# A change to a kernel

A Trainium2 kernel in raw Bass. Each change is traced through the code before it is run; then its result is given, and at the end why.

## The inputs

From the reference program:

~~~python
kernel_name = 'mk_gnn_resnorm_d2_gnn_r8_118ed0'
~~~

The reference program's inputs, by name, type and shape:

~~~text
x: float32 [6250, 256]
src: int32 [106250]
dst: int32 [106250]
edge_weight: float32 [106250]
edge_weight_n2: float32 [106250]
L0_gnn_gamma: float32 [256]
L0_gnn_beta: float32 [256]
L0_gnn_W_in: float32 [256, 256]
L0_gnn_b_in: float32 [256]
L0_gnn_W_out: float32 [256, 256]
L0_gnn_b_out: float32 [256]
L0_gnn_W_x2i: float32 [512, 512]
L0_gnn_b_x2i: float32 [512]
L0_gnn_W_h2h: float32 [256, 512]
L1_gnn_weight: float32 [256, 256]
L1_gnn_bias: float32 [256]
~~~

## The kernel

This version passes the check below. Parts that the changes do not touch are left out, as marked.

~~~python
import concourse.bass as bass
import concourse.mybir as mybir
from contextlib import ExitStack
P = 128
N, D, E = 6250, 256, 106250
NT = -(-N // P)
NTP = NT + 1
FULL = N // P
TAIL = N - FULL * P
CPG = 4
GE = CPG * P
NG = -(-(E // GE + NT) // 8) * 8
NG_PLAIN = -(-(-(-E // GE)) // 8) * 8
NC = NG * CPG
UR = 256
# ... lines 16 to 18 left out
MW = 260
# ... lines 20 to 34 left out
    def __init__(self, engine, semaphore, base=0):
        self.engine, self.semaphore, self.base, self.n = engine, semaphore, base, 0
# ... lines 37 to 45 left out
def over_tiles(engine, step, after=0, lag=1, turn=2):
    peeled = -(-lag // turn)
    for t in range(turn * peeled):
        step(t, t % turn)
    with engine.Fori(peeled, FULL // turn) as i:
        for s in range(turn):
            step(turn * i + s, s)
    for t in range(FULL, FULL + 1 + after):
        step(t, t % turn)
def gnn_program(nc, x, src, dst, edge_weight, edge_weight_n2, gamma, beta, w_in, b_in, w_out, b_out,
                w_x2i, b_x2i, w_h2h, w_l1, b_l1, out):
    ctx = ExitStack()
    with ctx:
        def sb(name, shape, dt=F32):
            return ctx.enter_context(nc.sbuf_tensor(name, shape, dt))
        def dram(name, shape, dt=F32):
            return nc.dram_tensor(name, shape, dt, kind="Internal").ap()
        class Semaphores(dict):
            def __missing__(self, name):
                self[name] = ctx.enter_context(nc.semaphore(name))
                return self[name]
        S = Semaphores()
# ... lines 68 to 76 left out
        work = sb("work", [P, max(6 * NC + 4096, RING * CPG * MW + 4 * GE + RING * 4 * MW)])
# ... lines 78 to 88 left out
        def part_c(k, n=1):
            return flat_c[:, k * NC:(k + n) * NC]
        raw_si, raw_di = area(0, [NC], I32), area(NC, [NC], I32)
        raw_place = area(0, [NC])
        raw = [area((2 + k) * NC, [NC]) for k in range(4)]
        win, mask, scan, rank, half_win, half_unit, upper_half, win_b = (part_c(k) for k in range(8))
        mask_i, scan_i = mask.bitcast(I32), scan.bitcast(I32)
        rec = part_c(8, 4).rearrange("p (c k) -> p c k", k=4)
        reload = part_c(8, 4).rearrange("p (h q k) -> p h q k", h=2, k=4)
        rec_put = sb("rec_put", [P, RING, 4])
        columns = sb("columns", [P, 4 * D + 7 * NC])
        wio = columns[:, 0:4 * D].rearrange("p (k n) -> p k n", k=2)
        slot_f, src_f, place = (columns[:, 4 * D + k * NC:4 * D + (k + 1) * NC] for k in range(3))
        slot, src_id = slot_f.bitcast(I32), src_f.bitcast(I32)
        carried = columns[:, 4 * D + 3 * NC:4 * D + 7 * NC].rearrange("p (c k) -> p c k", k=RW)
        back = columns[:, 0:4 * NU].rearrange("p (c k) -> p c k", k=2)
        wx = sb("wx", [P, 4, 2 * D])
        wh = sb("wh", [P, 2, 2 * D])
        back_id = wh[:, :, :].rearrange("p k n -> p (k n)").bitcast(I32)[:, 0:2 * NU]
        w1 = sb("w1", [P, 2, D])
        gamma_b, beta_b, b1_b = sb("gamma_b", [P, D]), sb("beta_b", [P, D]), sb("b1_b", [P, D])
        bias_b = sb("bias_b", [P, 4 * D])
        bio_b, bx_b = bias_b[:, 0:2 * D], bias_b[:, 2 * D:4 * D]
        mean_b, scale_b = sb("mean_b", [P, D]), sb("scale_b", [P, D])
        eps_c = sb("eps_c", [P, 1])
        dev = sb("dev", [P, 2])
        ident, ones, upper = sb("ident", [P, P]), sb("ones", [P, P]), sb("upper", [P, P])
        iota = sb("iota", [P, P])
        iota_w = sb("iota_w", [P, NTP])
        iota_u = flat_c[:, 12 * NC:12 * NC + NU]
        pcol = sb("pcol", [P, 1])
        cnt, ends, starts = sb("cnt", [P, NTP]), sb("ends", [P, NTP]), sb("starts", [P, NTP])
        alig, aligi = sb("alig", [P, NTP]), sb("aligi", [P, NTP], I32)
        basew, diag = sb("basew", [P, NTP]), sb("diag", [P, NTP])
        endcol = sb("endcol", [P, 1])
        dlow, dhigh = sb("dlow", [P, 2]), sb("dhigh", [P, 2])
        dlowi, dwini = sb("dlowi", [P, 2], I32), sb("dwini", [P, 2], I32)
        wide, widest = sb("wide", [P, 2]), sb("widest", [P, 1])
        flag = sb("flag", [1, 1], I32)
        low_tab = sb("low_tab", [1, NG], I32)
        low_two = sb("low_two", [1, NG // 2], I32)
        four_wins = sb("four_wins", [1, NU // 4], I32)
        wins_f = sb("wins_f", [1, NU // 4])
        pair_row = sb("pair_row", [1, NU // 2], I32)
        fill_row, flat_row = sb("fill_row", [1, NTP], I32), sb("flat_row", [1, 1], I32)
        zeros = sb("zeros", [P, UR // P, MW])
        stage = sb("stage", [P, RING, CPG], I32)
        bn6, mv, rstd = sb("bn6", [P, 2, 6]), sb("mv", [P, 4, 2]), sb("rstd", [P, 4, 1])
        mv_all, rstd_all = sb("mv_all", [P, NT, 2]), sb("rstd_all", [P, NT])
        big = area(0, [RING, CPG, MW])
        hot_at = RING * CPG * MW
        hot = area(hot_at, [2, CPG, P])
        hot_b = [area(hot_at + 1024 + k * GE, [CPG, P]) for k in range(2)] + [v.rearrange("p (a b) -> p a b", b=P) for v in (bio_b, bx_b)]
        hot_w = area(hot_at + 1024, [2, CPG, P])
        tab = area(hot_at + 2048, [2, D])
        place_b = area(hot_at + 2560, [2, GE])
        extra = hot_at + 3584
        cx, cg, ct = (area(extra + a, [n]) for a, n in ((0, D), (D, 3 * D), (4 * D, D)))
        pair = area(hot_at + 2048, [RING, 4, MW])
        gates_in = columns[:, 8 * D:8 * D + GATES * 4 * D].rearrange("p (k n) -> p k n", k=GATES)
        ub, gb = area(2048, [2, 2 * D]), area(3072, [2, 2 * D])
        st = area(hot_at, [2, 4, P])
        node_rows = area(hot_at + 2048, [2, D])
        result = area(3072, [4, D])
        xn, hn = area(hot_at + 1024, [2, D]), area(hot_at + 1536, [2, D])
        shifted = area(hot_at + 1024, [2, 2 * D])
        mean_t = area(hot_at + 2048, [2, P])
        last_hot = [hot[:, k, :, :] for k in range(2)] + [area(hot_at + 2304 + k * GE, [CPG, P]) for k in range(LAST_HOTS - 2)]
        last_rows = [big[:, k, :, 0:D] for k in range(RING)] + [area(hot_at + 2304 + (LAST_HOTS - 2) * GE, [CPG, D])] + [
            columns[:, 4 * NU + k * CPG * D:4 * NU + (k + 1) * CPG * D].rearrange("p (j d) -> p j d", d=D)
            for k in range(LAST_ROWS - RING - 1)]
        xs, xt = area(6 * NC, [RING, 2 * D]), area(6 * NC + 3904, [D])
        shift_t, bio_t, w_t = area(6 * NC + 2048, [2, P]), area(6 * NC + 2304, [4, P]), area(6 * NC + 2880, [8, P])
        const_row = xs[0:1, 2:4, :]
        in_sums = node_a[:, :, :].rearrange("p t d -> p (t d)").rearrange("p (k n) -> p k n", k=2)
        low_tiles = NTP // 2
        in_w_row = flat_c[0:1, low_tiles * MW:low_tiles * MW + NTP * P]
        in_w = sb("in_w", [P, NT])
        const_b = area(0, [2, 2 * D])
        def hot_flat(h):
# ... lines 169 to 175 stand in the diff
            return v.rearrange("(o n) -> o n", o=1)
        PLAIN, ALL = NG_PLAIN // RING, NG // RING
        PAIRS = NU // 2
        PAIRS_T = PAIRS // (PLAIN - FIRST)
        PACKED = NTP // 2
        LOW_BITS, WIN_BITS = 13, 6
        RANKED = 1 + (PACKED + 1) // 2
        BASES_T = 6
        BACK_TURNS = NU // (2 * RING)
        LAST = BACK_TURNS * RING
        LOADS_W = 11 * 16
        STATS = FULL // 2 + 1
        SUMMED = FULL // (2 * RING)
        SQUARED = SUMMED + 1 + FULL // 4
        SHIFTS = SQUARED + 5
        XPAIRS = FULL // 2
        X_SHIFT = 1 + XPAIRS // RING
        PREP = RANKED + 1
        block = ctx.enter_context(nc.Block())
        @block.sync
        def _(sp):
            sp.wait_ge(S["pads_set"], 1)
            full2 = (E - P * GE) // GE
            for a, to in ((src, raw_si), (dst, raw_di), (edge_weight, raw[2]), (edge_weight_n2, raw[3])):
                v = to.rearrange("p (h q) -> p h q", h=2)
                for s, d in ((a[0:P * GE].rearrange("(g q) -> g q", q=GE), v[:, 0, :]),
                             (a[P * GE:(P + full2) * GE].rearrange("(g q) -> g q", q=GE), v[0:full2, 1, :])):
                    sp.dma_start(d, s).then_inc(S["edges_loaded"], 16)
            sp.wait_ge(S["flagged"], 1)
            general = nc.sync.value_load(flag[0:1, 0:1], min_val=0, max_val=1)
            with sp.If(general):
                sp.wait_ge(S["re_empty"], 1)
                for g in range(NG // 16):
                    sp.dma_start(records[g * 16 * GE:(g + 1) * 16 * GE, :].rearrange("(p q) k -> p (q k)", p=P),
                                 rec[:, 0:16 * GE // P, :].rearrange("p q k -> p (q k)")).then_inc(S["re_cleared"], 16)
                sp.wait_ge(S["re_put"], 16 * NC)
                rv = records.rearrange("(h g q) k -> h g (q k)", h=2, q=GE)
                for hh in range(2):
                    sp.dma_start(reload[:, hh, :, :].rearrange("p q k -> p (q k)"), rv[hh]).then_inc(S["re_loaded"], 16)
            sp.wait_ge(S["lows"], 1)
            sp.dma_start(group_row.rearrange("(h g) -> g h", h=2), dlowi[:, :],
                         allow_slow_non_contiguous=True).then_inc(S["low_tabs"], 16)
            sp.dma_start(place_row.rearrange("(h g q) -> g h q", h=2, q=GE),
                         raw_place.rearrange("p (h q) -> p h q", h=2)).then_inc(S["places_stored"], 16)
            sp.wait_ge(S["low_tabs"], 16)
            sp.dma_start(low_tab[:, :], row_view(group_row)).then_inc(S["low_tabs"], 16)
            sp.wait_ge(S["places_stored"], 16)
            sp.wait_ge(S["low_tabs"], 32)
            sp.sem_inc(S["raw_read"], 1)
            def x_load(q, s):
                sp.dma_start(xs[:, s, :].rearrange("p (t d) -> p t d", t=2),
                             x[2 * q * P:(2 * q + 2) * P, :].rearrange("(t p) d -> p t d", p=P)).then_inc(S[f"xs_loaded{s}"], 16)
            sp.dma_start(xt[0:TAIL, :], x[FULL * P:N, :]).then_inc(S["xt_loaded"], 16)
            for q in range(XPAIRS):
                need(sp, S["x_used"], q - RING + 1)
                x_load(q, q % RING)
            for q in range(XPAIRS):
                need(sp, S["x_used"], XPAIRS - RING + q + 1 if q < RING else 0)
                need(sp, S["x_sq_used"], q - RING + 1)
                x_load(q, q % RING)
            sp.wait_ge(S["rows_ready"], 1)
            for w in range(NTP):
                r = nc.sync.value_load(fill_row[0:1, w:w + 1], min_val=0, max_val=NU * UR)
                sp.dma_start(messages[bass.ds(r, UR), :].rearrange("(p j) c -> p j c", p=P), zeros[:, :, :]).then_inc(S["zero_rows"], 16)
            sp.wait_ge(S["const_made"], 1)
            sp.dma_start(const_rows.rearrange("(o k) n -> o (k n)", o=1), const_row.rearrange("p k n -> p (k n)")).then_inc(S["const_moved"], 16)
            sp.wait_ge(S["const_moved"], 16)
            sp.wait_ge(S["prep_mm"], 4)
            sp.dma_start(cx, x[0:P, :]).then_inc(S["cx_loaded"], 16)
            def out_loads(g, s):
                need(sp, S["out_mm"], g - 1)
                r = nc.sync.value_load(low_tab[0:1, bass.ds(g, 1)], min_val=0, max_val=N - P)
                sp.dma_start(tab[:, s % 2, :], x[bass.ds(r, P), :]).then_inc(S[f"out_load{s % 2}"], 16)
                sp.dma_start(place_b[:, s % 2, :],
                             row_view(place_row[bass.ds(g * GE, GE)]).broadcast_to([P, GE])).then_inc(S[f"out_load{s % 2}"], 16)
            def out_turn(i):
                for s in range(RING):
                    out_loads(RING * i + s, s)
                    if s == 2 and is_tile(i):
                        sp.wait_ge(S["c_h"], i + 1)
# ... lines 256 to 298 left out
            sp.dma_start(const_b.rearrange("p k n -> p (k n)"),
                         const_rows.rearrange("(o k) n -> o (k n)", o=1).broadcast_to([P, 4 * D])).then_inc(S["const_moved"], 16)
# ... lines 301 to 329 left out
        def _(pool):
# ... lines 331 to 337 left out
            nc.gpsimd.memset(zeros[:, :, :], 0.0)
# ... lines 339 to 342 left out
            nc.gpsimd.iota(iota_w[:, :], [[1, NTP]], base=0, channel_multiplier=0,
# ... lines 344 to 346 left out
            with pool.If(general):
                pool.wait_ge(S["re_cleared"], 16 * (NG // 16))
                with pool.Fori(0, NC // RING) as i:
# ... lines 350 to 387 left out
            def x_and_new(t, s):
# ... lines 389 to 393 left out
                nc.gpsimd.tensor_tensor(xn[:, s % 2, :], new, gates_in[:, s % GATES, 3 * D:4 * D], ALU.add).then_inc(S["xn_made"], 1)
                y = tile_of(node_c, t)
                pool.wait_ge(S["hn_made"], t + 1)
                nc.gpsimd.tensor_tensor(y, hn[:, s % 2, :], gb[:, s % 2, 0:D], ALU.mult).then_inc(S["e_m"], 1)
# ... lines 398 to 400 left out
                nc.gpsimd.tensor_tensor(y, y, xn[:, s % 2, :], ALU.add).then_inc(S["e_y"], 1)
# ... lines 402 to 416 left out
        def _(act):
# ... lines 418 to 425 left out
            for d, s in ((wio[:, :, 0:D], w_in.rearrange("(k p) n -> p k n", p=P)),
# ... lines 427 to 430 left out
                         (gamma_b[:, :], row_view(gamma).broadcast_to([P, D])),
                         (beta_b[:, :], row_view(beta).broadcast_to([P, D])),
                         (bio_b[:, 0:D], row_view(b_in).broadcast_to([P, D])),
                         (bio_b[:, D:2 * D], row_view(b_out).broadcast_to([P, D])),
                         (bx_b, row_view(b_x2i).broadcast_to([P, 2 * D])),
                         (b1_b[:, :], row_view(b_l1).broadcast_to([P, D]))):
# ... lines 437 to 520 left out
            def gates_step(t, s):
# ... lines 522 to 531 left out
                if is_tile(t - 3):
# ... lines 533 to 537 left out
                    nc.scalar.activation(in_sums[:, :, bass.ds((t - 3) * P, P)], halves(zeros[:, 0, 0:D]), ACT.Copy).then_inc(S["in_cleared"], 1)
# ... lines 539 to 579 left out
        def _(pe):
# ... lines 581 to 650 left out
            nc.tensor.matmul(ps[7][:, 0:NU], ones[0:NT, :], mask[0:NT, 0:NU], start=True, stop=True).then_inc(S["place_sums"], 1)
# ... lines 652 to 831 left out
        def _(dve):
# ... lines 833 to 844 left out
            def mean_of(to, sums, n=N):
                link(V.tensor_scalar(to[:, :], sums[:, 0:D], 1.0 / n, None, ALU.mult))
                link(V.scalar_tensor_tensor(to[:, :], sums[:, D:2 * D], 1.0 / n, to[:, :], ALU.mult, ALU.add))
# ... lines 848 to 860 left out
            with dve.If(general):
# ... lines 862 to 868 left out
                for n in range(8):
                    k, hh = n // 2, n % 2
                    dve.wait_ge(S["re_turned"], n + 1)
                    o = rec[:, hh * NC // 2:(hh + 1) * NC // 2, k].rearrange("p (g j) -> p g j", j=CPG)
# ... lines 873 to 878 left out
                V.tensor_copy(win, mask_i)
                sub(V.tensor_copy(win_b, scan_i))
                sub(V.tensor_scalar(win_b, win_b, float(NT), None, ALU.is_equal))
                sub(V.tensor_tensor(win, win, win_b, ALU.add))
                sub(V.memset(rank, 0.0))
                with dve.Fori(0, NTP) as w:
                    chain = Chain(dve, S["re_count"], w * 4)
                    chain(V.tensor_scalar(mask, win, iota_w[:, bass.ds(w, 1)], None, ALU.is_equal))
                    chain(V.tensor_tensor_scan(scan, mask, mask, 0.0, ALU.add, ALU.max))
                    V.tensor_copy(cnt[:, bass.ds(w, 1)], scan[:, NC - 1:NC])
                    chain(V.tensor_tensor(mask, scan, mask, ALU.mult))
                    chain(V.tensor_tensor(rank, rank, mask, ALU.add))
# ... lines 891 to 894 left out
                sub(V.tensor_scalar(alig[:, :], aligi[:, :], float(GE), None, ALU.add))
                sub(V.tensor_tensor_scan(ends[:, :], alig[:, :], alig[:, :], 0.0, ALU.add, ALU.max))
                sub(V.tensor_tensor(starts[:, :], ends[:, :], alig[:, :], ALU.subtract))
                sub(V.scalar_tensor_tensor(basew[:, :], starts[:, :], -1.0, ps[6][:, 0:NTP], ALU.add, ALU.add))
                with dve.Fori(0, NTP) as w:
                    chain = Chain(dve, S["re_base"], w * 2)
                    chain(V.tensor_scalar(mask, win, iota_w[:, bass.ds(w, 1)], basew[:, bass.ds(w, 1)], ALU.is_equal, ALU.mult))
                    chain(V.tensor_tensor(rank, rank, mask, ALU.add))
                def hand(i):
# ... lines 904 to 906 left out
                    V.tensor_copy(stage[:, :, 0], rank[:, bass.ds(i * RING, RING)]).then_inc(S["re_handed"], 1)
# ... lines 908 to 910 left out
                with dve.Fori(1, NC // RING) as i:
# ... lines 912 to 936 left out
            for n in range(10):
                k, hh = n // 2, n % 2
                dve.wait_ge(S["columns_turned"], n + 1)
                c = slice(hh * NC // 2, (hh + 1) * NC // 2)
# ... lines 941 to 952 left out
            V.tensor_copy(win, mask_i)
            link(V.tensor_copy(carried[:, :, 2], scan_i))
            V.memset(rank, 0.0)
            link(V.tensor_scalar(upper_half, win, float(PACKED), None, ALU.is_ge))
            link(V.scalar_tensor_tensor(half_win, upper_half, -float(PACKED), win, ALU.mult, ALU.add))
            link(V.tensor_scalar(half_unit, upper_half, 4095.0, 1.0, ALU.mult, ALU.add))
# ... lines 959 to 961 left out
            def x_shift(i, s):
                def run():
                    dve.wait_ge(S[f"xs_loaded{s}"], 16 * (i - X_SHIFT + XPAIRS // RING + 1))
                    mean = mean_b[:, :].rearrange("p (o d) -> p o d", o=1).broadcast_to([P, 2, D])
                    v = xs[:, s, :].rearrange("p (t d) -> p t d", t=2)
                    V.tensor_tensor(v, v, mean, ALU.subtract).then_inc(S["x_shifted"], 1)
                return run
            def x_shift_last():
                dve.wait_ge(S["x_sq_used"], XPAIRS - RING + 1)
                V.tensor_tensor(xs[0:TAIL, 0, 0:D], xt[0:TAIL, :], mean_b[0:TAIL, :], ALU.subtract).then_inc(S["x_shifted"], 1)
            def x_variance():
                dve.wait_ge(S["x_sq_used"], XPAIRS + 1)
                mean_of(scale_b, ps[1])
                dve.sem_inc(S["x_var"], 1)
            def x_affine():
                dve.wait_ge(S["x_var"], 2)
                link(V.reciprocal(scale_b[:, :], scale_b[:, :]))
                dve.wait_ge(S["weights"], LOADS_W)
                link(V.tensor_tensor(scale_b[:, :], scale_b[:, :], gamma_b[:, :], ALU.mult))
                link(V.tensor_tensor(mean_b[:, :], mean_b[:, :], scale_b[:, :], ALU.mult))
                link(V.tensor_tensor(mean_b[:, :], beta_b[:, :], mean_b[:, :], ALU.subtract))
                dve.sem_inc(S["x_var"], 1)
            def keep_affine():
                dve.wait_ge(S["affine_turned"], 1)
                V.tensor_copy(dev[:, :], ps[0][:, 0:D].rearrange("p (k n) -> p k n", k=2)[:, :, 0])
                link(V.tensor_copy(shift_t, halves(ps[0][:, D:2 * D])))
                dve.sem_inc(S["affine_kept"], 1)
            def add_biases():
                dve.wait_ge(S["prep_mm"], 1)
                V.tensor_tensor(bio_b, bio_b, ps[1][:, :], ALU.add)
                V.tensor_tensor(bx_b, bx_b, ps[2][:, :], ALU.add)
                for k in range(2):
                    last = V.tensor_scalar(wh[:, k, :], wh[:, k, :], dev[:, k:k + 1], None, ALU.mult)
                link(last)
                dve.sem_inc(S["biases"], 1)
            def scale_product(c):
                dve.wait_ge(S["prep_mm"], 3 + c)
                for k in range(2):
                    last = V.tensor_scalar(wx[:, 2 * c + k, :], ps[1 + 2 * k][:, :], dev[:, k:k + 1], None, ALU.mult)
                link(last)
                dve.sem_inc(S["w_scaled"], 1)
            def hot_in(g, s):
                need(dve, S["in_mm"], g - 1)
                V.tensor_tensor(hot[:, s % 2, :, :], iota[:, :].rearrange("p (o n) -> p o n", o=1).broadcast_to([P, CPG, P]),
                                place[:, bass.ds(g * CPG, CPG)].rearrange("p (c o) -> p c o", o=1).broadcast_to([P, CPG, P]),
                                ALU.is_equal).then_inc(S["in_hot"], 1)
            def two_lows(i, s):
                v = V.value_load(low_two[0:1, bass.ds(2 * i + s // 2, 1)], min_val=0, max_val=((N - P) << LOW_BITS) + N - P)
                return [(v & ((1 << LOW_BITS) - 1)).with_bounds(min_val=0, max_val=N - P),
                        (v >> LOW_BITS).with_bounds(min_val=0, max_val=N - P)]
            def add_in(g, s, low):
                dve.wait_ge(S["in_mm"], g + 1)
                need(dve, S["in_added"], g)
                o = in_sums[:, :, bass.ds(low, P)]
                V.tensor_tensor(o, o, halves(ps[4 + s % 2][:, 0:D]), ALU.add).then_inc(S["in_added"], 1)
            def in_turn(i, beside=(), first=False, last=False):
                for s in range(RING):
                    g = RING * i + s
                    hot_in(g, s)
                    steps = beside[s::RING]
                    for step in steps[:1]:
                        step()
                    if s == 0 and not first:
                        lows = two_lows(i - 1, 2)
                    elif s % 2:
                        lows = two_lows(i, s - 1)
                    if not (first and s == 0):
                        add_in(g - 1, (s - 1) % RING, lows[(s - 1) % 2])
                        if not (last and s > 0):
                            dve.sem_inc(S["may"], 1)
                            stage_in(g + RING - 1, (s - 1) % RING)
                    for step in steps[1:]:
                        step()
            def in_start(lo):
                dve.sem_inc(S["may"], 1)
                for s in range(RING):
                    stage_in(lo * RING + s, s)
            def in_end(hi):
                add_in(hi * RING - 1, RING - 1, two_lows(hi - 1, 2)[1])
            def rank_steps(k):
                def step(n, do):
                    def run():
                        dve.wait_ge(S["rank_chain"], k * 4 + n + 1)
                        do().then_inc(S["rank_chain"], 1)
# ... lines 1046 to 1066 stand in the diff
                return [steps[b * n + a] for a in range(n) for b in range(RING)]
            dve.sem_inc(S["rank_chain"], 1)
            dve.wait_ge(S["low_tabs"], 32)
            lows = low_tab[:, :].rearrange("p (n u) -> p n u", u=2)
            link(V.tensor_scalar(low_two[:, :], lows[:, :, 1], LOW_BITS, None, ALU.logical_shift_left))
            link(V.tensor_tensor(low_two[:, :], low_two[:, :], lows[:, :, 0], ALU.bitwise_or))
            in_turn(0, first=True)
            with dve.Fori(1, X_SHIFT) as i:
                in_turn(i, in_order(rank_steps(2 * i - 2) + rank_steps(2 * i - 1)))
            x_mean()
            with dve.Fori(X_SHIFT, RANKED - 1) as i:
                ranks = rank_steps(2 * i - 2) + rank_steps(2 * i - 1)
                in_turn(i, in_order([step for s in range(RING) for step in ranks[2 * s:2 * s + 2] + [x_shift(i, s)]]))
            x_shift_last()
            in_turn(RANKED - 1, in_order(rank_steps(PACKED - 1)))
            x_variance()
            dve.wait_ge(S["rank_chain"], 4 * PACKED + 1)
            V.tensor_copy(mask_i, rank)
            link(V.tensor_copy(aligi[:, 0:PACKED], cnt[:, 0:PACKED]))
            V.tensor_scalar(scan_i, mask_i, 12, None, ALU.logical_shift_right)
            V.tensor_scalar(aligi[:, PACKED:NTP], aligi[:, 0:PACKED], 12, None, ALU.logical_shift_right)
            link(V.tensor_scalar(aligi[:, 0:PACKED], aligi[:, 0:PACKED], 4095, None, ALU.bitwise_and))
            link(V.tensor_scalar(mask_i, mask_i, 4095, None, ALU.bitwise_and))
            V.tensor_copy(cnt[:, :], aligi[:, :])
            V.tensor_copy(rank, mask_i)
            link(V.tensor_copy(half_unit, scan_i))
            dve.sem_inc(S["counted"], 1)
            link(V.tensor_tensor(half_unit, half_unit, rank, ALU.subtract))
            link(V.tensor_tensor(half_unit, half_unit, upper_half, ALU.mult))
            link(V.tensor_tensor(rank, rank, half_unit, ALU.add))
            dve.wait_ge(S["place_sums"], 1)
            link(V.tensor_copy(aligi[:, :], ps[7][:, 0:NTP]))
            link(V.tensor_scalar(aligi[:, :], aligi[:, :], ~(UR - 1), None, ALU.bitwise_and))
            link(V.tensor_scalar(alig[:, :], aligi[:, :], float(UR), None, ALU.add))
            link(V.tensor_tensor_scan(ends[:, :], alig[:, :], alig[:, :], 0.0, ALU.add, ALU.max))
            link(V.tensor_tensor(starts[:, :], ends[:, :], alig[:, :], ALU.subtract))
            link(V.scalar_tensor_tensor(basew[:, :], starts[:, :], -1.0, ps[6][:, 0:NTP], ALU.add, ALU.add))
            link(V.tensor_tensor(diag[:, :], ends[:, :], ident[:, 0:NTP], ALU.mult))
            link(V.tensor_reduce(endcol[:, :], diag[:, :], AX.X, ALU.add))
            link(V.tensor_scalar(mask[:, 0:NU], iota_u, endcol[:, :], None, ALU.is_ge))
            dve.sem_inc(S["counted"], 1)
            link(V.tensor_scalar(starts[:, :], ends[:, :], float(-UR), None, ALU.add))
            V.tensor_copy(fill_row[:, 0:NT], starts[0:1, 0:NT])
            V.tensor_copy(fill_row[:, NT:NTP], ends[0:1, NT - 1:NT])
            link(V.tensor_copy(flat_row[:, :], starts[0:1, NT - 1:NT]))
            link(V.tensor_scalar(flat_row[:, :], flat_row[:, :], ~(2 * UR - 1), None, ALU.bitwise_and))
            link(V.tensor_copy(starts[0:1, 0:1], flat_row[:, :]))
            V.tensor_scalar(pair_row[:, :], iota_u[0:1, :].rearrange("p (q u) -> p q u", u=2)[:, :, 0], starts[0:1, 0:1],
                            None, ALU.min)
            dve.wait_ge(S["place_sums"], 2)
            wins = ps[7][0:1, 0:NU].rearrange("p (n u) -> p n u", u=4)
            link(V.tensor_copy(wins_f[:, :], wins[:, :, 3]))
            for u in (2, 1, 0):
                link(V.scalar_tensor_tensor(wins_f[:, :], wins_f[:, :], float(1 << WIN_BITS), wins[:, :, u], ALU.mult, ALU.add))
            link(V.tensor_copy(four_wins[:, :], wins_f[:, :]))
            dve.sem_inc(S["rows_ready"], 1)
            dve.sem_inc(S["base_chain"], 1)
            prep = {PREP: x_affine, PREP + 1: keep_affine, PREP + 2: add_biases, PREP + 4: lambda: scale_product(0), PREP + 5: lambda: scale_product(1)}
            for i in range(RANKED, FIRST - 1):
                if i in prep:
                    prep[i]()
                in_turn(i, in_order([step for n in range(BASES_T) for step in base_steps((i - RANKED) * BASES_T + n)]))
            in_turn(FIRST - 1, in_order([step for w in range((FIRST - 1 - RANKED) * BASES_T, NTP) for step in base_steps(w)]),
                    last=True)
            in_end(FIRST)
            dve.wait_ge(S["in_added"], RING * FIRST)
            dve.wait_ge(S["base_chain"], 2 * NTP + 1)
            link(V.tensor_copy(slot, rank))
            dve.sem_inc(S["slots_ready"], 1)
            link(V.memset(in_w_row, 0.0))
            def add_weights(g, h, low):
                dve.wait_ge(S["w_mm"], g + 1)
                need(dve, S["w_added"], g)
                o = in_w_row[:, bass.ds(low, P)]
                V.tensor_tensor(o, o, ps[4 + h][0:1, 0:P], ALU.add).then_inc(S["w_added"], 1)
            def out_turn(i, tiles):
                for s in range(RING):
                    g, h = RING * i + s, s % 2
                    dve.wait_ge(S[f"out_load{h}"], (2 * i + s // 2 + 1) * 32)
                    need(dve, S["out_mm"], g - 1)
                    V.tensor_scalar(hot_flat(h)[:, 0:GE], place_b[:, h, :], pcol[:, :], None, ALU.is_equal).then_inc(S["out_hot"], 1)
# ... lines 1148 to 1152 left out
                    V.tensor_tensor(hot_w[:, h, :, :], iota[:, :].rearrange("p (o n) -> p o n", o=1).broadcast_to([P, CPG, P]),
                                    place[:, bass.ds(g * CPG, CPG)].rearrange("p (c o) -> p c o", o=1).broadcast_to([P, CPG, P]),
                                    ALU.is_equal).then_inc(S["w_hot"], 1)
# ... lines 1156 to 1159 left out
                    if s == 0 and tiles:
# ... lines 1161 to 1164 left out
                        chain(V.tensor_tensor(row, cx, scale_b[:, :], ALU.mult))
                        V.tensor_tensor(row, row, mean_b[:, :], ALU.add).then_inc(S["c_h"], 1)
                    if s == 2 and tiles:
                        dve.wait_ge(S["c_mm"], i + 1)
                        V.tensor_tensor(cg[:, 0:2 * D], ps[7][:, :], bx_b, ALU.add).then_inc(S["c_sum"], 1)
# ... lines 1170 to 1191 left out
            def hot_back(q, k, n):
                dve.wait_ge(S[f"back_load{k}"], 16 * n)
                need(dve, S["back_mm"], 2 * (q - RING + 1))
                V.tensor_tensor(hot_b[k], iota[:, :].rearrange("p (o n) -> p o n", o=1).broadcast_to([P, CPG, P]),
                                pair[:, k, :, D + 2:D + 3].broadcast_to([P, CPG, P]), ALU.is_equal).then_inc(S["back_hot"], 1)
# ... lines 1197 to 1199 left out
            def add_back(q, k, u, w):
# ... lines 1201 to 1203 left out
                V.tensor_tensor(o, o, ps[2 * (k % 2) + u][:, 0:SUMS], ALU.add).then_inc(S["back_added"], 1)
# ... lines 1205 to 1259 left out
            def gates_step(t, s):
                r = 1 - s
                if is_tile(t - 1):
# ... lines 1263 to 1267 left out
                    chain(V.scalar_tensor_tensor(u, const_b[:, 0, :], in_w[:, bass.ds(t - 1, 1)], ps[2 + r][:, :], ALU.mult, ALU.add))
                    chain(V.scalar_tensor_tensor(u, const_b[:, 1, :], node_c[:, bass.ds(t - 1, 1), D], u, ALU.mult, ALU.add))
                    b = (now[0][1] - 1 if now[0] else t - 1) % GATES
                    dve.wait_ge(S[f"gates_load{b}"], gates_loads(t))
                    V.tensor_tensor(u, u, gates_in[:, b, 0:2 * D], ALU.add).then_inc(S["gate_sums"], 1)
                if is_tile(t - 4):
                    stats(tile_of(node_c, t - 4), t - 4, s)
                if is_tile(t - 5):
                    dve.wait_ge(S["e_mv"], t - 4)
                    V.tensor_scalar(mv_all[:, bass.ds(t - 5, 1), :].rearrange("p a d -> p (a d)"), mv[:, r, :], 0.0, None,
                                    ALU.add).then_inc(S["mv_kept"], 1)
# ... lines 1279 to 1285 left out
            def normalise(t):
                V.tensor_scalar(tile_of(node_c, t), tile_of(node_c, t), mv_all[:, bass.ds(t, 1), 0], rstd_all[:, bass.ds(t, 1)],
                                ALU.subtract, ALU.mult).then_inc(S["x1_made"], 1)
# ... lines 1289 to 1341 left out
            def shift_pair(k, s):
                need(dve, S["x1_sq_used"], k - 1)
                mean = mean_b[:, :].rearrange("p (o d) -> p o d", o=1).broadcast_to([P, 2, D])
# ... lines 1345 to 1354 left out
            def inverse_deviation():
                dve.wait_ge(S["d_var"], 2)
                link(V.tensor_scalar(scale_b[:, :], scale_b[:, :], 1e-4, None, ALU.add))
                link(V.reciprocal(scale_b[:, :], scale_b[:, :]))
                dve.sem_inc(S["d_var"], 1)
            def scale_weights():
                dve.wait_ge(S["d_turned"], 1)
                V.tensor_scalar(mean_t, halves(ps[6][:, 0:D]), -1.0, None, ALU.mult)
                link(V.tensor_copy(dev[:, :], ps[7][:, 0:D].rearrange("p (k n) -> p k n", k=2)[:, :, 0]))
                for k in range(2):
                    last = V.tensor_scalar(w1[:, k, :], w1[:, k, :], dev[:, k:k + 1], None, ALU.mult)
# ... lines 1366 to 1370 left out
            def add_shift(t, n):
                bias = b1_b[:, :].rearrange("p (o d) -> p o d", o=1).broadcast_to([P, n, D])
                o = node_c[:, bass.ds(t, n), 0:D]
                V.tensor_tensor(o, o, bias, ALU.add).then_inc(S["x1_biased"], 1)
                dve.wait_ge(S["x1_biased"], 3 * (t // 2 if isinstance(t, int) else now[0] - SHIFTS) + 1)
                for u in range(n):
                    o = tile_of(node_c, t + u)
                    V.scalar_tensor_tensor(o, mean_b[:, :], node_c[:, bass.ds(t + u, 1), D + 1], o, ALU.mult, ALU.add).then_inc(S["x1_biased"], 1)
            def hot_second(g):
                need(dve, S["second_mm"], g - LAST_HOTS + 1)
                for j in range(CPG):
                    last = V.tensor_scalar(last_hot[g % LAST_HOTS][:, j, :], iota[:, :], back[:, g * CPG + j:g * CPG + j + 1, 1],
                                           back[:, g * CPG + j:g * CPG + j + 1, 0], ALU.is_equal, ALU.mult)
                last.then_inc(S["second_hot"], 1)
            def add_second(g, wins):
                dve.wait_ge(S["second_mm"], g + 1)
                for k, w in enumerate(wins):
                    need(dve, S["second_adds"], g * 2 + k)
                    last = V.tensor_tensor(tile_of(node_a, w), tile_of(node_a, w), ps[g % LAST_HOTS][:, k * D:(k + 1) * D], ALU.add)
# ... lines 1390 to 1435 left out
            def second_step(t, s):
# ... lines 1437 to 1440 left out
                if is_tile(t - 1):
                    y = tile_of(node_c, t - 1)
                    dve.wait_ge(S["e_mm"], NT + t)
                    V.tensor_tensor(y, y, ps[2 + r][:, 0:D], ALU.add).then_inc(S["e_y"], 1)
                if is_tile(t - 2):
                    stats(tile_of(node_c, t - 2), NT + t - 2, two % 2)
                if is_tile(t - 4):
                    need(dve, S[f"result_stored{s}"], 16 * ((t - 4) // 4) if isinstance(t, int) else 16 * (now[0] - 1))
                    dve.wait_ge(S["l_rstd"], t - 3)
                    V.tensor_scalar(result[:, s, :], tile_of(node_c, t - 4), mv[:, s, 0:1], rstd[:, s, :],
                                    ALU.subtract, ALU.mult).then_inc(S["result"], 1)
# ... lines 1452 to 1482 left out
~~~

## The check

Each version is built for the chip and then run in the instruction-level simulator with its race detector on. The run must end, and the outputs must be finite and agree with the reference within bounds. A version can fail by a data race, a semaphore race, a deadlock, NaN or inf, wrong values, a read of memory that it has not written, or a refusal by the build. The simulator fills memory that was never written with NaN and refuses most reads of bytes that still belong to an earlier tile. The race detector takes semaphore waits and drains, with what follows from them, as order. Queue order serves between TensorE's matmuls and transposes, except in the row-tile case below; on another engine it does not order a compute instruction's write after an earlier compute instruction's read, whatever the distance. It also counts as data races, when nothing orders them, two engines on one PSUM bank and 32-partition quadrant, reads included; two matmuls from different row tiles of one tiling mode into one bank and quadrant; and two Pool instructions in which different Q7 cores both read or both write the same 16 partitions, the cores being counted from each operand's start partition. A wait on an engine's compute instruction covers its earlier compute instructions. Most reads of SBUF or PSUM bytes last written under another tensor's name are refused, padding included.

## Change 1, to the kernel above

~~~diff
--- before.py
+++ after.py
@@ -169,7 +169,11 @@
             return hot[:, h, :, :].rearrange("p a b -> p (a b)")
         def halves(v):
             return v.rearrange("p (k n) -> p k n", k=2)
-        ps = [ctx.enter_context(nc.psum_tensor(f"ps{i}", [P, 2 * D], F32)) for i in range(8)]
+        def bank(name, n=1):
+            return ctx.enter_context(nc.psum_tensor(name, [P, n * 2 * D], F32))
+        ps, two_banks = [bank(f"ps{i}") for i in range(6)], bank("ps67", 2)
+        ps += [two_banks[:, k * 2 * D:(k + 1) * 2 * D] for k in range(2)]
+        picked = two_banks[:, 0:NC]
         def tile_of(table, t, d=D):
             return table[:, bass.ds(t, 1), 0:d].rearrange("p o d -> p (o d)")
         def row_view(v):
@@ -1046,21 +1050,21 @@
                     return run
                 def pick():
                     V.tensor_scalar(cnt[:, bass.ds(k, 1)], scan[:, NC - 1:NC], 0.0, None, ALU.add)
-                    return V.scalar_tensor_tensor(mask, half_win, iota_w[:, bass.ds(k, 1)], scan, ALU.is_equal, ALU.mult)
-                return [step(0, lambda: V.scalar_tensor_tensor(mask, half_win, iota_w[:, bass.ds(k, 1)], half_unit,
+                    return V.scalar_tensor_tensor(picked, half_win, iota_w[:, bass.ds(k, 1)], scan, ALU.is_equal, ALU.mult)
+                return [step(0, lambda: V.scalar_tensor_tensor(picked, half_win, iota_w[:, bass.ds(k, 1)], half_unit,
                                                                ALU.is_equal, ALU.mult)),
-                        step(1, lambda: V.tensor_tensor_scan(scan, mask, mask, 0.0, ALU.add, ALU.max)),
+                        step(1, lambda: V.tensor_tensor_scan(scan, picked, zeros[:, 0, 0:1].broadcast_to([P, NC]), 0.0, ALU.add, ALU.max)),
                         step(2, pick),
-                        step(3, lambda: V.tensor_tensor(rank, rank, mask, ALU.add))]
+                        step(3, lambda: V.tensor_tensor(rank, rank, picked, ALU.add))]
             def base_steps(w):
                 def step(n, do):
                     def run():
                         dve.wait_ge(S["base_chain"], w * 2 + n + 1)
                         do().then_inc(S["base_chain"], 1)
                     return run
-                return [step(0, lambda: V.tensor_scalar(mask, win, iota_w[:, bass.ds(w, 1)], basew[:, bass.ds(w, 1)],
+                return [step(0, lambda: V.tensor_scalar(picked, win, iota_w[:, bass.ds(w, 1)], basew[:, bass.ds(w, 1)],
                                                         ALU.is_equal, ALU.mult)),
-                        step(1, lambda: V.tensor_tensor(rank, rank, mask, ALU.add))]
+                        step(1, lambda: V.tensor_tensor(rank, rank, picked, ALU.add))]
             def in_order(steps):
                 n = -(-len(steps) // RING)
                 steps = steps + [lambda: None] * (n * RING - len(steps))
~~~

### Trace

1. The diff, hunk by hunk.
 - Allocation: `ps` was eight tensors of [P, 512] fp32. It becomes six, plus one tensor `ps67` of [P, 1024]; `ps[6]` and `ps[7]` are views of its halves, and `picked = two_banks[:, 0:NC]`.
 - `rank_steps`: the temporary `mask` (SBUF) becomes `picked` (PSUM) in steps 0, 1, 2 and 3. The scan's second tensor becomes a broadcast of `zeros[:, 0, 0:1]`.
 - `base_steps`: `mask` becomes `picked` in both steps. Semaphores and counts are unchanged.

2. Sizes. E // GE = 106250 // 512 = 207 and NT = 49, so their sum is 256, a multiple of 8. NG = 256, NC = 1024. `picked` covers 1024 fp32 = 4096 bytes, which is exactly both banks of `ps67`. Six banks and two make eight, or 16 KiB per partition, the whole of PSUM. `ps[7]` starts 512 * 4 = 2048 bytes in, at a bank boundary, so `ps[7][:, 0:NU]` still stays in one bank. `ps[6][:, 0:NTP]` slices a view instead of a tensor; the kernel already slices views in this way, as with `wio[:, :, 0:D]` over `columns`.

3. Are the operands legal? Step 0 reads `half_win` and `half_unit` from SBUF and writes fp32 to PSUM. Step 1 reads `picked` from PSUM and `zeros` from SBUF, and writes `scan` in SBUF. Step 2 reads `half_win` and `scan`, both SBUF. Step 3 reads `rank` (SBUF) and `picked`. The Trainium skill (PSUM) allows VectorE one tensor input from PSUM and says that a second one reads as zeros. Every instruction here has at most one, and the scan's old form `mask, mask` is just what the zeros replace. Writes are 4 bytes wide. An operand spanning two banks is covered by the skill's advanced details for reads; the one-bank limit is stated for matmul outputs.

4. Does the scan keep its values? Before, the state was max(state + m, m), with m one of 0, 1 or 4096. The state is never negative, so the max returned state + m. Now it is max(state + m, 0), again state + m. Column trip: state 0, m 4096 gives 4096; next m 0 gives 4096; next m 1 gives 4097. The last column holds the total, at most 1024 * 4096 = 2^22, exact in fp32. `cnt` still takes `scan[:, NC - 1:NC]`.

5. Who writes `zeros` before the scan reads it? Pool does, by `nc.gpsimd.memset(zeros[:, :, :], 0.0)` at line 338. The `iota_w` iota is at line 343, after it on the same engine. Rank step 0 on DVE reads `iota_w[:, bass.ds(k, 1)]`, so DVE has to be ordered after that iota before it; the lines that order it are left out. Under the check's rule, a wait on an engine's compute instruction covers its earlier compute instructions, and the memset is earlier. The printed lines write `zeros` nowhere else. The shape is [P, 1] broadcast to [P, 1024], matching `picked`.

6. Chain by hand. `dve.sem_inc(S["rank_chain"], 1)` gives 1. For k = 0, step 0 waits for 1 and makes 2, writing `picked`; step 1 waits for 2 and reads it; step 2 waits for 3 and overwrites it after step 1 is done; step 3 waits for 4, reads and makes 5. For k = 1, step 0 waits for 5, so its write follows the read by step 3. PACKED = 25, so the last step, for k = 24, waits for 100 and makes 101, which equals `4 * PACKED + 1`. The write after read on DVE is therefore ordered by a semaphore on every trip.

7. Does the rank phase meet another engine in banks 6 and 7? The printed lines give `in_mm` the banks `ps[4 + s % 2]`, the x variance `ps[1]`, and the affine turn `ps[0]`. The PE lines in between (581 to 650) are mostly left out. The place sums use `ps[6]` and `ps[7]`: PE's operands for them come from `cnt`, and the first `counted` increment stands after `dve.wait_ge(S["rank_chain"], 4 * PACKED + 1)`, so the scratch is dead by then. No printed line puts PE or ACT there during the ranks.

8. Does the base phase overwrite place sums still needed? `basew` is made from `ps[6][:, 0:NTP]` under `link`; `aligi` reads `ps[7]` after `place_sums` 1. `dve.wait_ge(S["place_sums"], 2)` then covers PE's second product, `ps[7][:, 0:NU]`. The copies of `wins` into `wins_f` are links, followed by `four_wins`, `rows_ready` and `base_chain`. Only then does base step 0 write `picked`, so every printed read precedes it.

9. Base chain. For w = 0 the waits are 1 and 2; for w = 25, 51 and 52; for w = 49, 99 and 100, ending at 101 = `2 * NTP + 1`. Step 1 reads `rank` and `picked`, one from PSUM. Interleaved prep reads `ps[0]`, `ps[1]`, `ps[2]` and `ps[3]`, and `add_in` reads banks 4 and 5. Transposes feeding `w_t` and `bio_t` have their banks in left-out lines.

10. Next user of `ps[7]` after the bases: `c_mm`, added in `out_turn`. PE's `out_turn` waits for DVE's `out_hot`, issued after `dve.wait_ge(S["base_chain"], 2 * NTP + 1)`. An increment that follows this wait covers the last `picked` read. PSUM's `has_written` bits are untouched by DVE writes; the printed place product has `start=True`, so it overwrites.

11. Does anything lose data by `mask` no longer being written? `mask_i` is wholly filled by `V.tensor_copy(mask_i, rank)` before its use, and `mask[:, 0:NU]` is written by `iota_u ... is_ge` before PE reads it. The general branch keeps its own `mask` uses. No stale read arises, and the old hazard of base steps against PE's read of `mask` goes away.

12. Weighing. Values, limits, chain order and first writes all close. The riskiest new access is DVE writing both banks throughout two phases; it is closed by `counted` standing after the rank wait, and by `place_sums` 2 before the bases. What remains is an unprinted use of those banks by PE or ACT. The forecast is that the version passes.

Verdict before the run: it passes the check (chance of passing: 75 in 100).

### Result

The version passed the check. It also gave the right result on a Trainium2 chip.

## Why change 1 passed

A near version failed with a data race:

~~~text
PsumBankConflict: PSUM bank conflict (core 0): PE WRITE(ps23) and the earlier DVE READ(ps23) both use PSUM bank 2, partitions 0-31, and nothing orders them: the earlier instruction is DVE instruction #473 and engine PE is only synchronized with DVE instructions through #472.
Prior Instruction I-14092 : DVE TensorTensor wait:S[base_chain]>=34 out=[dt.float32@node_c_set+3072:[[13000, 128], [1, 1024]]] in=[dt.float32@node_c_set+3072:[[13000, 128], [1, 1024]], dt.float32@ps23_set:[[1024, 128], [1, 1024]]] op=AluOpType.add  update:S[base_chain]++1
[cut]
~~~

From that version to this one:

~~~diff
--- before.py
+++ after.py
@@ -172,6 +172,6 @@
         def bank(name, n=1):
             return ctx.enter_context(nc.psum_tensor(name, [P, n * 2 * D], F32))
-        ps_01, two_banks, ps_47 = [bank(f"ps{i}") for i in range(2)], bank("ps23", 2), [bank(f"ps{i}") for i in range(4, 8)]
-        ps = ps_01 + [two_banks[:, k * 2 * D:(k + 1) * 2 * D] for k in range(2)] + ps_47
+        ps, two_banks = [bank(f"ps{i}") for i in range(6)], bank("ps67", 2)
+        ps += [two_banks[:, k * 2 * D:(k + 1) * 2 * D] for k in range(2)]
         picked = two_banks[:, 0:NC]
         def tile_of(table, t, d=D):
~~~

The easiest place to break is the choice of banks. `picked` spans two whole PSUM banks, and base steps keep using it while `prep` work runs beside them. By the Trainium skill's PSUM page, a TensorE write and a VectorE read on one bank and quadrant at once collide.

The near version put the scratch in `ps23`. Its message names a DVE add waiting for `S[base_chain]>=34`, which is base step 1 of w = 16, and an unordered PE write to bank 2. With RANKED = 14, w = 16 falls in turn 16 = PREP + 1, just after `keep_affine` signals `affine_kept`. One turn later `add_biases` waits for `prep_mm` and reads `ps[2][:, :]`. The PE write is therefore likely the prep product for `ps[2]`; its line is left out.

This version takes `bank("ps67", 2)`. The prep functions read only `ps[0]` to `ps[3]`, and `add_in` reads `ps[4 + s % 2]`. The printed neighbours of banks 6 and 7 are fenced: `counted` follows `dve.wait_ge(S["rank_chain"], 4 * PACKED + 1)`; the bases follow `dve.wait_ge(S["place_sums"], 2)` and the reads of `ps[7]`; the slot copy follows `dve.wait_ge(S["base_chain"], 2 * NTP + 1)`.

The trace in hindsight. Steps 7 to 9 decided it: banks 6 and 7 are clear of the printed prep and `add_in` banks, and the place sums are fenced on both sides.

Step 7 is incomplete in "PE's operands for them come from `cnt`": the printed place product takes `ones[0:NT, :]` and `mask[0:NT, 0:NU]`. Step 11 is false in "the old hazard of base steps against PE's read of `mask`": `dve.wait_ge(S["place_sums"], 2)` already preceded the base steps.

Step 5 rested on left-out lines that order DVE after the `iota_w` iota, and steps 7, 9 and 10 on left-out PE lines. The result settles these for the check, and settles that the build accepts a VectorE write across two banks.

To carry over. When VectorE scratch moves from SBUF into PSUM, list which banks TensorE writes during every phase in which the scratch is live, including work interleaved beside it, and find the wait on each side of any shared bank.
